# A change to a kernel

A Trainium2 kernel in raw Bass. Each change is traced through the code before it is run; then its result is given, and at the end why.

## The inputs

From the reference program:

~~~python
kernel_name = 'mk_macaron_d1_jaxref_r8_de7a00'
~~~

The reference program's inputs, by name, type and shape:

~~~text
L0_attn_x: float32 [8, 256, 128]
L0_attn_w_q: float32 [128, 128]
L0_attn_w_k: float32 [128, 128]
L0_attn_w_v: float32 [128, 128]
L0_attn_w_o: float32 [128, 128]
L0_ffn_Wg: float32 [128, 8]
L0_ffn_bg: float32 [8]
L0_ffn_W1: float32 [8, 128, 512]
L0_ffn_b1: float32 [8, 512]
L0_ffn_W2: float32 [8, 512, 128]
L0_ffn_b2: float32 [8, 128]
L0_ffn_gamma: float32 [128]
L0_ffn_beta: float32 [128]
~~~

## The kernel

This version passes the check below. Parts that the changes do not touch are left out, as marked.

~~~python
from contextlib import ExitStack
import concourse.bass as bass
import numpy as np
from concourse import mybir
F32 = mybir.dt.float32
F32R = mybir.dt.float32r
U32 = mybir.dt.uint32
ALU = mybir.AluOpType
ACT = mybir.ActivationFunctionType
AX = mybir.AxisListType
P = 128
BATCH, SEQ, D = 8, 256, 128
HEADS, HD = 16, 8
EXPERTS, HID = 8, 512
LN_EPS = 1e-5
TOKENS = BATCH * SEQ
TILES = TOKENS // P
GROUP = 512
GROUPS = TOKENS // GROUP
GT = GROUP // P
CH = HID // P
STEPS = GROUPS * EXPERTS
BT = SEQ // P
HG = 4
SLOT = P // HG
TU = 16
SU = 8
SCALE = HD ** -0.5
SMALL = 9
M0, M1 = 6, 7
class Steps:
    def __init__(self, base):
        self.base, self.n = base, 0
    def up(self):
        self.n += 1
        return 1
    def now(self):
        return self.base + self.n
GATE_STEPS = 8
CLOCK_UNITS = (0, 2, 4, 9, 10, 12)
START_SCORES, START_SCORES_T = 1, 1
def build(nc, x, w1, w2, wg, bg, b1, b2, gamma, beta, watt, rope, sel, ones_at, eye, iota8, out):
    with ExitStack() as ctx:
        def sb(name, shape, dt=F32):
            return ctx.enter_context(nc.sbuf_tensor(name, shape, dt))
        def sem(name):
            return ctx.enter_context(nc.semaphore(name))
        ps = ctx.enter_context(nc.psum_tensor("ps", [P, 8, 512], F32))
        gate_rows = nc.dram_tensor("gate_rows", [2 * GROUPS, EXPERTS, GROUP], F32, kind="Internal").ap()
# ... lines 50 to 69 left out
        neg_half, euler, eps = small[:, 0, :], small[:, 1, :], small[:, 2, :]
# ... lines 71 to 84 left out
        mx = pick1[:, :, :].rearrange("p (t a) e -> p t (a e)", t=BT)
        rden = sb("rden", [P, HEADS])
# ... lines 87 to 89 left out
        ring_g = sb("ring_g", [P, CH * GROUP])
# ... lines 91 to 108 left out
        shift = ring_lo[:, 2048:3072]
# ... lines 110 to 121 left out
        consts_set, halved, eye_split = sem("consts_set"), sem("halved"), sem("eye_split")
        w_hi_done, w_split = sem("w_hi_done"), sem("w_split")
        def norm_sems(kind):
            return sem(f"{kind}_stats"), sem(f"{kind}_var_ready"), sem(f"{kind}_rstd_ready")
# ... lines 126 to 135 left out
        up_filled, gelu_done, lo_done = sem("up_filled"), sem("gelu_done"), sem("lo_done")
        down_filled, scaled, acc_done = sem("down_filled"), sem("scaled"), sem("acc_done")
        att_split, shift_zeroed, ones_set = sem("att_split"), sem("shift_zeroed"), sem("ones_set")
        a_ln_done, a_xt_filled, a_xhi_done, a_xlo_done = (
            sem("a_ln_done"), sem("a_xt_filled"), sem("a_xhi_done"), sem("a_xlo_done"))
        qk_filled, cos_done, qks_filled, sin_done, rot_ready = (
            sem("qk_filled"), sem("cos_done"), sem("qks_filled"), sem("sin_done"), sem("rot_ready"))
        v_filled, v_ready, sel_filled, qk4_ready = sem("v_filled"), sem("v_ready"), sem("sel_filled"), sem("qk4_ready")
        s_filled, max_done, shift_ready = sem("s_filled"), sem("max_done"), sem("shift_ready")
        qs_filled, qs_ready = sem("qs_filled"), sem("qs_ready")
        t_filled, exp_done = sem("t_filled"), sem("exp_done")
        pv_filled, y4_ready, yq_filled, y_ready = sem("pv_filled"), sem("y4_ready"), sem("yq_filled"), sem("y_ready")
        yt_filled, ythi_done, yt_ready, o_filled, att_done = (
            sem("yt_filled"), sem("ythi_done"), sem("yt_ready"), sem("o_filled"), sem("att_done"))
        stored = sem("stored")
        block = ctx.enter_context(nc.Block())
        def tiles(g, n=GT):
            return bass.ds(g * n, n)
        @block.sync
        def _(sp):
            def store_gates(n):
                sp.wait_ge(gt_copied, n + 1)
                sp.dma_start(gate_rows[bass.ds(n, 1), :, :].rearrange("a e n -> (a e) n"),
                             gates_t[:, :]).then_inc(gt_stored, 16)
                sp.wait_ge(gt_stored, 16 * n + 16)
            def load_gates(n, e):
                sp.dma_start(gate_b[:, e, :],
                             gate_rows[bass.ds(n, 1), e, :].broadcast_to([P, GROUP])).then_inc(gate_b_loaded[e], 16)
            def store_x(g):
                sp.wait_ge(x_done, GROUPS + g + 1)
                sp.dma_start(out[tiles(g), :, :].rearrange("t p d -> p t d"),
                             x_tok[:, tiles(g), :]).then_inc(stored, 16)
            def next_gates(phase, g):
                n = phase * GROUPS + g
                store_gates(n + 1)
                for e in range(EXPERTS):
                    sp.wait_ge(scaled, n * EXPERTS + e + 1)
                    load_gates(n + 1, e)
            sp.dma_start(x_tok[:, 0:GT, :], x[0:GT, :, :].rearrange("t p d -> p t d")).then_inc(x_loaded[0], 16)
            sp.dma_start(ident[:, :], eye).then_inc(eye_loaded, 16)
            for e in range(EXPERTS):
# ... lines 177 to 182 left out
                if e == 0:
                    for dst, src in ((wg_sb[:, :], wg), (bg_sb[:, :], bg), (b1_sb[:, :, :], b1), (b2_sb[:, :], b2),
                                     (gam[:, :], gamma), (bet[:, :], beta), (iota_sb[:, :], iota8),
                                     (rope_sb[:, :, :], rope), (shift_row[:, :], ones_at)):
                        sp.dma_start(dst, src).then_inc(small_loaded, 16)
            for phase in range(2):
                store_gates(phase * GROUPS)
                for e in range(EXPERTS):
                    if phase and e == 3:
                        sp.wait_ge(att_done, BATCH + 1)
                    load_gates(phase * GROUPS, e)
                if phase == 0:
                    next_gates(0, 0)
                    sp.wait_ge(w_split, EXPERTS)
                    sp.dma_start(sel_raw, sel).then_inc(att_loaded, 16)
                    sp.dma_start(wa_raw, watt).then_inc(att_loaded, 16)
                    with sp.Fori(1, GROUPS - 1) as g:
                        next_gates(0, g)
                else:
                    next_gates(1, 0)
                    with sp.Fori(1, GROUPS - 1) as g:
# ... lines 204 to 209 left out
        def _(gp):
            def rstd_of(norm, i, n):
                _, var_ready, rstd_ready = norm
                gp.wait_ge(var_ready, i + 1)
                gp.tensor_tensor(rstd[:, 0:n], mv[:, 0:n, 1], eps[:, 0:n], ALU.add).then_inc(rstd_ready, 1)
                gp.wait_ge(rstd_ready, 2 * i + 1)
                gp.tensor_tensor(rstd[:, 0:n], rstd[:, 0:n], neg_half[:, 0:n], ALU.pow).then_inc(rstd_ready, 1)
            def gate_exp(n):
                gp.wait_ge(gap_ready, n + 1)
                gp.tensor_tensor(e2[:, :], euler[:, :], gap[:, :], ALU.pow).then_inc(e2_ready, 1)
            def split_low(e):
                gp.wait_ge(w_hi_done, e + 1)
                gp.tensor_tensor(w_lo[:, :, e, :], w_raw[:, :, e, :], w_hi[:, :, e, :].bitcast(F32),
                                 ALU.subtract).then_inc(w_split, 1)
            def add_beta(n, g):
                gp.wait_ge(ln_done, n + 1)
                gp.tensor_tensor(x_tok[:, tiles(g), :], x_tok[:, tiles(g), :],
                                 bet[:, :].unsqueeze(1).broadcast_to([P, GT, D]), ALU.add).then_inc(beta_added, 1)
            def low_rotated(b, p):
                gp.wait_ge(rot_hi_done, b + 1)
                gp.tensor_tensor(rot_lo[:, p, :, :], rot, rot_hi[:, p, :, :].bitcast(F32),
                                 ALU.subtract).then_inc(rot_ready, 1)
            def body(phase, g, first=False, last=False):
                n = phase * GROUPS + g
                for e in range(EXPERTS):
                    if e:
                        gp.wait_ge(scaled, n * EXPERTS + e + 1)
                        gp.wait_ge(acc_done, n * EXPERTS + e)
                        gp.tensor_tensor(acc[:, :], acc[:, :], tmp[:, e % 2, :], ALU.add).then_inc(acc_done, 1)
                    if first and e + 4 < EXPERTS:
                        split_low(e + 4)
                    if e == 0 and not (isinstance(g, int) and g == 0):
                        rstd_of(post_norm, n - 1, GT)
                    if e == 1 and not last:
                        rstd_of(pre_norm, n + 1, GT)
                    if e == 3:
                        add_beta(n, g)
                    if e == 5 and not last:
                        gate_exp(n + 1)
                    if last and phase == 0:
                        if e in (1, 3):
                            rstd_of(att_norm, e // 2, BT)
                        if e == 6:
                            low_rotated(0, 0)
                        if e == 7:
                            low_rotated(1, 1)
                if last:
                    rstd_of(post_norm, n, GT)
            def batch(b, p, norm, more):
                if more:
                    low_rotated(b + 2, p)
                if norm:
                    rstd_of(att_norm, b + 3, BT)
            gp.memset(neg_half[:, :], -0.5).then_inc(consts_set, 1)
            gp.memset(euler[:, :], float(np.exp(1.0))).then_inc(consts_set, 1)
            gp.memset(eps[:, :], LN_EPS).then_inc(consts_set, 1)
            gp.wait_ge(consts_set, 3)
            rstd_of(pre_norm, 0, GT)
            gp.wait_ge(small_loaded, 16 * SMALL)
            gp.tensor_scalar(bet[:, :], bet[:, :], 0.5, None, ALU.mult).then_inc(halved, 1)
            gp.tensor_scalar(gam[:, :], gam[:, :], 0.5, None, ALU.mult).then_inc(halved, 1)
            gp.wait_ge(halved, 2)
            split_low(0)
            gate_exp(0)
            split_low(1)
            split_low(2)
            split_low(3)
            body(0, 0, first=True)
            with gp.Fori(1, GROUPS - 1) as g:
                body(0, g)
            body(0, GROUPS - 1, last=True)
            rstd_of(att_norm, 2, BT)
            batch(0, 0, True, True)
            with gp.Fori(0, 2) as i:
                batch(2 * i + 1, 1, True, True)
                batch(2 * i + 2, 0, True, True)
            batch(5, 1, False, True)
            rstd_of(pre_norm, GROUPS, GT)
            gate_exp(GROUPS)
            body(1, 0)
            with gp.Fori(1, GROUPS - 1) as g:
                body(1, g)
            body(1, GROUPS - 1, last=True)
        @block.tensor
        def _(pe):
            def pass3(out_ap, wh, wl, vh, vl, start=True, stop=True):
                pe.matmul(out_ap, wh, vh, start=start, stop=False)
                pe.matmul(out_ap, wh, vl, start=False, stop=False)
                return pe.matmul(out_ap, wl, vh, start=False, stop=stop)
            def transpose_x(n, bank=M0):
                pe.wait_ge(ln_done, n + 1)
                for t in range(GT):
                    mm = pe.transpose(ps[:, bank, t * P:(t + 1) * P], xn[:, t, :], ident[:, :])
                mm.then_inc(xt_filled, 1)
            def router(n, bank=M1):
                pe.wait_ge(xt_copied, n + 1)
                for t in range(GT):
                    mm = pe.matmul(ps[:, bank, t * EXPERTS:(t + 1) * EXPERTS], x_t[:, t * P:(t + 1) * P],
                                   wg_sb[:, :], start=True, stop=True)
                mm.then_inc(logits_filled, 1)
            def transpose_gates(n, bank=M1):
                pe.wait_ge(gates_ready, n + 1)
                for t in range(GT):
                    mm = pe.transpose(ps[0:EXPERTS, bank, t * P:(t + 1) * P], gates[:, t, :], ident[:, :])
                mm.then_inc(gt_filled, 1)
            def base(n, g):
                pe.wait_ge(gt_copied, n + 1)
                cols = bass.ds(g * GROUP, GROUP)
                pe.matmul(ps[:, M0, :], b2_sb[:, :], gates_t[:, :], start=True, stop=False)
                pe.matmul(ps[:, M0, :], ident_r[:, :], x_hi[:, cols], start=False, stop=False)
                pe.matmul(ps[:, M0, :], ident_r[:, :], x_lo[:, cols], start=False, stop=True).then_inc(base_filled, 1)
            def up(n, g, e, split=False):
# ... lines 322 to 326 left out
                cols = bass.ds(g * GROUP, GROUP)
                for c in range(CH):
                    if not (isinstance(s, int) and s == 0):
                        pe.wait_ge(gelu_done, (s - 1) * CH + c + 1)
                    w = slice(c * P, (c + 1) * P)
                    pass3(ps[:, c, :], w_hi[:, 0, e, w], w_lo[:, 0, e, w], x_hi[:, cols], x_lo[:, cols])\
                        .then_inc(up_filled, 1)
            def down(n, e):
                s = n * EXPERTS + e
                if not (isinstance(s, int) and s < 2):
                    pe.wait_ge(scaled, s - 1)
                for c in range(CH):
                    pe.wait_ge(lo_done, s * CH + c + 1)
                    w = slice(c * P, (c + 1) * P)
                    mm = pass3(ps[:, 4 + e % 2, :], w_hi[:, 1, e, w], w_lo[:, 1, e, w],
                               g_hi[:, e % 2, c, :], g_lo[:, e % 2, c, :], c == 0, c == CH - 1)
                mm.then_inc(down_filled, 1)
            def transpose_out(n, bank=M1):
                pe.wait_ge(acc_done, EXPERTS * (n + 1))
                for t in range(GT):
                    mm = pe.transpose(ps[:, bank, t * P:(t + 1) * P], acc[:, t * P:(t + 1) * P], ident[:, :])
                mm.then_inc(tail_filled, 1)
            def a_transpose_x(b):
                pe.wait_ge(a_ln_done, b + 1)
                for t in range(BT):
                    mm = pe.transpose(ps[:, M1, t * P:(t + 1) * P], xn[:, t, :], ident[:, :])
                mm.then_inc(a_xt_filled, 1)
            def project(p, first_w):
                for m in range(2):
                    mm = pass3(ps[:, M0, m * SEQ:(m + 1) * SEQ], wa_hi[:, first_w + m, :], wa_lo[:, first_w + m, :],
                               ax_hi[:, p, :], ax_lo[:, p, :])
                return mm
            def qk(b, p):
                pe.wait_ge(a_xlo_done, b + 1)
                project(p, 0).then_inc(qk_filled, 1)
            def qk_swapped(b, p):
                pe.wait_ge(cos_done, b + 1)
                project(p, 2).then_inc(qks_filled, 1)
            def values(b, p):
                for t in range(BT):
                    rows = slice(t * P, (t + 1) * P)
                    mm = pass3(ps[:, M0, rows], ax_hi[:, p, rows], ax_lo[:, p, rows], wa_hi[:, 4, :], wa_lo[:, 4, :])
                mm.then_inc(v_filled, 1)
            def start_attention(e):
                if e == 3:
                    a_transpose_x(0)
                if e == 5:
                    pe.wait_ge(att_split, 3)
                    qk(0, 0)
                    a_transpose_x(1)
                if e == 6:
                    qk_swapped(0, 0)
                if e == 7:
                    pe.wait_ge(sin_done, 1)
                    qk(1, 1)
            def body(phase, g, first=False, last=False):
                n = phase * GROUPS + g
                for e in range(EXPERTS):
                    down(n, e)
                    if e + 2 < EXPERTS:
                        up(n, g, e + 2, first)
                    elif not last:
                        up(n + 1, g + 1, e + 2 - EXPERTS)
                    if not last:
                        if e == 3:
                            transpose_x(n + 1)
                        if e == 4:
                            router(n + 1)
                        if e == 6:
                            transpose_gates(n + 1)
                        if e == 7:
                            base(n + 1, g + 1)
                    elif phase == 0:
                        start_attention(e)
                if phase or not last:
                    transpose_out(n)
            def first_head():
                transpose_x(0)
                pe.wait_ge(small_loaded, 16 * SMALL)
                router(0)
                up(0, 0, 0, True)
                transpose_gates(0)
                base(0, 0)
                up(0, 0, 1, True)
            def second_head():
                pe.wait_ge(gt_copied, GROUPS + 1)
                up(GROUPS, 0, 0)
                base(GROUPS, 0)
                up(GROUPS, 0, 1)
            def place(b, p, g):
                if g == 0:
                    pe.wait_ge(rot_ready, b + 1)
                for m in range(2):
                    o = ps[:, M1 - g % 2, m * SEQ:(m + 1) * SEQ]
                    pe.matmul(o, sel_r[:, 2 * m, g, :], rot_hi[:, p, m, :], start=True, stop=False)
                    mm = pe.matmul(o, sel_r[:, 2 * m + 1, g, :], rot_lo[:, p, m, :], start=False, stop=True)
                mm.then_inc(sel_filled, 1)
            def keep_clock(bank, times):
                for _ in range(times):
                    pe.matmul(ps[:, bank, :], ident_r[:, :], sel_r[:, 0, :, :], start=True, stop=True)
            def scores(b, p, *us):
                for u in us:
                    pair, t, jp = u // 4, u // 2 % 2, u % 2
                    pe.wait_ge(max_done, SU * b + u + 1)
                    if u % 4 == 0:
                        pe.wait_ge(qk4_ready, 4 * b + 2 * pair + 2)
                    if isinstance(b, int) and b == 0:
                        keep_clock(2 * (u % 2), START_SCORES)
                    for gg in range(2):
                        for jj in range(2):
                            r = slice(SLOT * (2 * jp + jj), SLOT * (2 * jp + jj + 1))
                            mm = pe.matmul(ps[:, 2 * (u % 2) + jj, gg * SEQ:(gg + 1) * SEQ],
                                           qk4[r, p, 2 * pair + gg, 0, t * P:(t + 1) * P],
                                           qk4[r, p, 2 * pair + gg, 1, :], start=True, stop=True)
                    mm.then_inc(s_filled, 1)
            def place_shifted(b, p, pair):
                pe.wait_ge(shift_ready, 2 * b + pair + 1)
# ... lines 444 to 454 left out
                mm.then_inc(qs_filled, 1)
            def scores_t(b, p, *us):
                for u in us:
                    pair, t, j = u // 8, u // 4 % 2, u % 4
# ... lines 459 to 469 left out
            def weigh(b, p, pair, *parts):
                if 0 in parts:
                    pe.wait_ge(exp_done, TU * b + 8 * pair + 8 + 2)
                for part in parts:
                    gg, t = part // 2, part % 2
                    for j in range(4):
                        h = 4 * (2 * pair + gg) + j
                        mm = pe.matmul(ps[SLOT * j:SLOT * (j + 1), M0 + pair, gg * SEQ:(gg + 1) * SEQ],
                                       v4[:, p, t, h, :], prob[:, 8 * pair + 4 * t + j, gg * SEQ:(gg + 1) * SEQ],
                                       start=(t == 0), stop=(t == BT - 1))
                if 3 in parts:
                    mm.then_inc(pv_filled, 1)
            def turn_y(b, t):
                pe.wait_ge(y4_ready, 2 * b + 2)
                for g in range(HG):
                    mm = pe.transpose(ps[:, M1 - t, g * P:(g + 1) * P], y4[:, g, t * P:(t + 1) * P], ident[:, :])
                mm.then_inc(yq_filled, 1)
            def transpose_y(b):
                pe.wait_ge(y_ready, 2 * b + 2)
                for t in range(BT):
                    mm = pe.transpose(ps[:, M1, t * P:(t + 1) * P], y_tok[:, t, :], ident[:, :])
                mm.then_inc(yt_filled, 1)
            def project_out(b):
                pe.wait_ge(yt_ready, b + 1)
                for t in range(BT):
                    rows = slice(t * P, (t + 1) * P)
                    mm = pass3(ps[:, M1, rows], yt_hi[:, rows], yt_lo[:, rows], wa_hi[:, 5, :], wa_lo[:, 5, :])
                mm.then_inc(o_filled, 1)
            def batch(b, p, tail=True, place_next=True, project_next=True):
                q, last = 1 - p, not place_next
                if place_next:
                    if tail:
                        pe.wait_ge(att_done, b)
                    pe.wait_ge(qs_ready, 2 * b + 1)
                    place(b + 1, q, 0)
# ... lines 505 to 523 left out
                else:
                    pe.wait_ge(att_done, b)
                if project_next:
                    a_transpose_x(b + 2)
# ... lines 528 to 590 left out
            def attention():
                place(0, 0, 0)
                qk_swapped(1, 1)
                pe.wait_ge(sin_done, 2)
                place(0, 0, 1)
                transpose_out(GROUPS - 1, 3)
                pe.wait_ge(qk4_ready, 1)
                place(0, 0, 2)
                scores(0, 0, 0)
                pe.wait_ge(qk4_ready, 2)
                place(0, 0, 3)
                pe.wait_ge(post_ready, GROUPS)
                scores(0, 0, 1)
                pe.wait_ge(ones_set, 1)
                pe.wait_ge(qk4_ready, 4)
                values(0, 0)
                scores(0, 0, 2, 3, 4)
                pe.wait_ge(shift_zeroed, 1)
                place_shifted(0, 0, 0)
                scores(0, 0, 5, 6, 7)
                batch(0, 0, tail=False)
                with pe.Fori(0, 2) as i:
                    batch(2 * i + 1, 1)
                    batch(2 * i + 2, 0)
                batch(5, 1)
                batch(6, 0, project_next=False)
                batch(7, 1, place_next=False, project_next=False)
                pe.wait_ge(att_done, BATCH)
                weigh(BATCH - 1, 1, 1, 0, 1, 2, 3)
                turn_y(BATCH - 1, 0)
                turn_y(BATCH - 1, 1)
                transpose_y(BATCH - 1)
                project_out(BATCH - 1)
# ... lines 624 to 637 left out
        def _(act):
            def copy_x(n, g, bank=M0):
                act.wait_ge(xt_filled, n + 1)
                act.activation(x_t[:, :], ps[:, bank, :], ACT.Copy)
                act.activation(x_hi[:, bass.ds(g * GROUP, GROUP)], ps[:, bank, :], ACT.Copy).then_inc(xt_copied, 1)
            def copy_gates(n, bank=M1):
                act.wait_ge(gt_filled, n + 1)
                if not (isinstance(n, int) and n == 0):
                    act.wait_ge(gt_stored, 16 * n)
                act.activation(gates_t[:, :], ps[0:EXPERTS, bank, :], ACT.Copy).then_inc(gt_copied, 1)
            def gelu(n, e):
                s = n * EXPERTS + e
                if not (isinstance(s, int) and s < 2):
                    act.wait_ge(down_filled, s - 1)
                for c in range(CH):
                    act.wait_ge(up_filled, s * CH + c + 1)
                    act.activation(g_hi[:, e % 2, c, :], ps[:, c, :], ACT.Gelu, bias=b1_sb[:, e, c:c + 1])
                    if not (isinstance(s, int) and s == 0):
                        act.wait_ge(lo_done, (s - 1) * CH + c + 1)
                    act.activation(g_full[:, c, :], ps[:, c, :], ACT.Gelu, bias=b1_sb[:, e, c:c + 1])\
                        .then_inc(gelu_done, 1)
            def a_copy_x(b, p):
                act.wait_ge(a_xt_filled, b + 1)
                act.activation(ax_hi[:, p, :], ps[:, M1, 0:SEQ], ACT.Copy).then_inc(a_xhi_done, 1)
            def body(phase, g, last=False):
                n = phase * GROUPS + g
                for e in range(EXPERTS):
                    if e + 2 < EXPERTS:
                        gelu(n, e + 2)
                    elif not last:
                        gelu(n + 1, e + 2 - EXPERTS)
                    if not last:
                        if e == 3:
                            copy_x(n + 1, g + 1)
                        if e == 6:
                            copy_gates(n + 1)
                    elif phase == 0 and e in (3, 5):
                        a_copy_x(e // 2 - 1, e // 2 - 1)
            def copy_values(b, p):
                act.wait_ge(v_filled, b + 1)
                act.activation(v4[:, p, :, :, 0:HD],
                               ps[:, M0, 0:SEQ].rearrange("p (t h c) -> p t h c", t=BT, h=HEADS),
                               ACT.Copy).then_inc(v_ready, 1)
            def copy_placed(b, p, g):
                act.wait_ge(sel_filled, 4 * b + g + 1)
                act.activation(qk4[:, p, g, :, :], ps[:, M1 - g % 2, :].rearrange("p (m n) -> p m n", m=2),
                               ACT.Identity, bias=shift_row[:, :]).then_inc(qk4_ready, 1)
            def copy_shifted(b, pair):
                act.wait_ge(qs_filled, 2 * b + pair + 1)
                act.activation(qs4[:, 2 * pair:2 * pair + 2, :],
                               ps[:, M1 - pair, :].rearrange("p (g n) -> p g n", g=2), ACT.Copy).then_inc(qs_ready, 1)
            def exps(b, *us):
                for u in us:
                    act.wait_ge(t_filled, TU * b + u + 1)
                    act.activation(prob[:, u, :], ps[:, 4 + u % 2, :], ACT.Exp, scale=SCALE).then_inc(exp_done, 1)
            def copy_weighed(b, pair):
                act.wait_ge(pv_filled, 2 * b + pair + 1)
                act.activation(y4[:, 2 * pair:2 * pair + 2, :],
                               ps[:, M0 + pair, :].rearrange("p (g n) -> p g n", g=2), ACT.Copy).then_inc(y4_ready, 1)
            def copy_y(b):
                act.wait_ge(yt_filled, b + 1)
                act.activation(yt_hi, ps[:, M1, 0:SEQ], ACT.Copy).then_inc(ythi_done, 1)
            def batch(b, p, tail=True, place_next=True, project_next=True):
                q, last = 1 - p, not place_next
                if place_next:
                    copy_placed(b + 1, q, 0)
                    copy_placed(b + 1, q, 1)
                exps(b, 0, 1)
                if place_next:
                    copy_placed(b + 1, q, 2)
                copy_shifted(b, 1)
                exps(b, 2)
                if place_next:
                    copy_placed(b + 1, q, 3)
                exps(b, 3)
                if project_next:
                    a_copy_x(b + 2, p)
                exps(b, 4, 5, 6, 7)
                if tail:
                    copy_weighed(b - 1, 1)
                exps(b, 8)
                if last:
                    copy_x(GROUPS, 0, 2)
                exps(b, 9)
                if place_next:
                    copy_values(b + 1, q)
                exps(b, 10)
                if place_next:
                    copy_shifted(b + 1, 0)
                exps(b, 11)
                if tail:
                    copy_y(b - 1)
                exps(b, 12, 13)
                copy_weighed(b, 0)
                exps(b, 14, 15)
                if last:
                    copy_gates(GROUPS, 3)
            def attention():
                copy_placed(0, 0, 0)
                copy_placed(0, 0, 1)
                copy_placed(0, 0, 2)
                copy_placed(0, 0, 3)
                copy_values(0, 0)
                copy_shifted(0, 0)
                batch(0, 0, tail=False)
                with act.Fori(0, 2) as i:
                    batch(2 * i + 1, 1)
                    batch(2 * i + 2, 0)
                batch(5, 1)
                batch(6, 0, project_next=False)
                batch(7, 1, place_next=False, project_next=False)
                copy_weighed(BATCH - 1, 1)
                copy_y(BATCH - 1)
            act.wait_ge(small_loaded, 16 * SMALL)
            copy_x(0, 0)
            gelu(0, 0)
            copy_gates(0)
            gelu(0, 1)
            with act.Fori(0, GROUPS - 1) as g:
                body(0, g)
            body(0, GROUPS - 1, last=True)
            act.sem_inc(exp_done, 2)
            act.wait_ge(ones_set, 1)
            act.wait_ge(att_split, 3)
            attention()
            gelu(GROUPS, 0)
            gelu(GROUPS, 1)
            body(1, 0)
            with act.Fori(1, GROUPS - 1) as g:
                body(1, g)
            body(1, GROUPS - 1, last=True)
        @block.vector
        def _(vec):
            def norm_stats(src, count, norm, i):
                stats_done, var_ready, _ = norm
                for t in range(count):
                    vec.bn_stats(stats[:, t, :], src(t)).then_inc(stats_done, 1)
                vec.wait_ge(stats_done, (i + 1) * count)
                vec.memset(pad, 0.0)
                for t in range(count):
                    aggr = vec.bn_aggr(mv[:, t, :], stats[:, t, :])
                aggr.then_inc(var_ready, 1)
            def norm_apply(dst, src, count, norm, i):
                _, var_ready, rstd_ready = norm
                vec.wait_ge(var_ready, i + 1)
                vec.wait_ge(rstd_ready, 2 * i + 2)
                for t in range(count):
                    last = vec.tensor_scalar(dst(t), src(t), mv[:, t, 0:1], rstd[:, t:t + 1],
                                             ALU.subtract, ALU.mult)
                return last
            def x_tile(g, t, n):
                return x_tok[:, bass.ds(g * n + t, 1), :].rearrange("p a d -> p (a d)")
            def norm_in(g, n, stats_part=True, apply_part=True):
                if stats_part:
                    norm_stats(lambda t: x_tile(g, t, GT), GT, pre_norm, n)
                if apply_part:
                    norm_apply(lambda t: xn[:, t, :], lambda t: x_tile(g, t, GT), GT, pre_norm, n)\
                        .then_inc(ln_done, 1)
            def low_x(n, g, bank=M0):
                vec.wait_ge(xt_copied, n + 1)
                cols = bass.ds(g * GROUP, GROUP)
                vec.tensor_tensor(x_lo[:, cols], ps[:, bank, :], x_hi[:, cols].bitcast(F32),
                                  ALU.subtract).then_inc(xlo_done, 1)
            def gating(n, first_part=True, second_part=True, bank=M1):
                iota_b = iota_sb[:, :].unsqueeze(1).broadcast_to([P, GT, EXPERTS])
                if first_part:
                    at = Steps(n * GATE_STEPS)
                    vec.wait_ge(logits_filled, n + 1)
                    vec.tensor_tensor(logits[:, :, :], ps[:, bank, 0:GT * EXPERTS].rearrange("p (t e) -> p t e", t=GT),
                                      bg_sb[:, :].unsqueeze(1).broadcast_to([P, GT, EXPERTS]),
                                      ALU.add).then_inc(gate_steps, at.up())
                    vec.wait_ge(gate_steps, at.now())
                    vec.memset(pad, 0.0)
                    for t in range(GT):
                        op = vec.max(top[:, t, :], logits[:, t, :])
                    op.then_inc(gate_steps, at.up())
                    vec.wait_ge(gate_steps, at.now())
                    vec.tensor_tensor(gap, top[:, :, 1], top[:, :, 0], ALU.subtract).then_inc(gap_ready, 1)
                    for t in range(GT):
                        op = vec.max_index(top_at[:, t, :], top[:, t, :], logits[:, t, :])
                    op.then_inc(gate_steps, at.up())
                    vec.wait_ge(gate_steps, at.now())
                    vec.tensor_copy(top_f[:, :, :], top_at[:, :, 0:2]).then_inc(gate_steps, at.up())
                    vec.wait_ge(gate_steps, at.now())
                    vec.tensor_tensor(pick1[:, :, :], iota_b, top_f[:, :, 0:1].broadcast_to([P, GT, EXPERTS]),
                                      ALU.is_equal)
                    vec.tensor_tensor(gates[:, :, :], iota_b, top_f[:, :, 1:2].broadcast_to([P, GT, EXPERTS]),
                                      ALU.is_equal)
                if second_part:
                    at = Steps(n * GATE_STEPS + 4)
                    vec.wait_ge(e2_ready, n + 1)
                    vec.tensor_scalar(share2[:, :], e2, 1.0, None, ALU.add).then_inc(gate_steps, at.up())
                    vec.wait_ge(gate_steps, at.now())
                    vec.reciprocal(share1, share2[:, :]).then_inc(gate_steps, at.up())
                    vec.wait_ge(gate_steps, at.now())
                    vec.tensor_tensor(share2[:, :], e2, share1, ALU.mult).then_inc(gate_steps, at.up())
                    vec.tensor_tensor(pick1[:, :, :], pick1[:, :, :],
                                      share1.unsqueeze(2).broadcast_to([P, GT, EXPERTS]), ALU.mult)
                    vec.wait_ge(gate_steps, at.now())
                    vec.tensor_tensor(gates[:, :, :], gates[:, :, :],
                                      share2[:, :].unsqueeze(2).broadcast_to([P, GT, EXPERTS]),
                                      ALU.mult).then_inc(gate_steps, at.up())
                    vec.wait_ge(gate_steps, at.now())
                    vec.tensor_tensor(gates[:, :, :], gates[:, :, :], pick1[:, :, :], ALU.add).then_inc(gates_ready, 1)
                    assert 4 + at.n == GATE_STEPS
            def scale_out(n, e):
                s = n * EXPERTS + e
                vec.wait_ge(down_filled, s + 1)
                vec.wait_ge(gate_b_loaded[e], 16 * n + 16)
                if not (isinstance(s, int) and s < 2):
                    vec.wait_ge(acc_done, s - 1)
                vec.tensor_tensor(tmp[:, e % 2, :], ps[:, 4 + e % 2, :], gate_b[:, e, :],
                                  ALU.mult).then_inc(scaled, 1)
                if e == 0:
                    vec.wait_ge(scaled, s + 1)
                    vec.wait_ge(base_filled, n + 1)
                    vec.tensor_tensor(acc[:, :], ps[:, M0, :], tmp[:, 0, :], ALU.add).then_inc(acc_done, 1)
            def low_g(n, e):
                s = n * EXPERTS + e
                for c in range(CH):
                    vec.wait_ge(gelu_done, s * CH + c + 1)
                    vec.tensor_tensor(g_lo[:, e % 2, c, :], g_full[:, c, :], g_hi[:, e % 2, c, :].bitcast(F32),
                                      ALU.subtract).then_inc(lo_done, 1)
            def finish(g, n, stats_part=True, apply_part=True, bank=M1):
                if stats_part:
                    vec.wait_ge(tail_filled, n + 1)
                    norm_stats(lambda t: ps[:, bank, t * P:(t + 1) * P], GT, post_norm, n)
                if apply_part:
                    norm_apply(lambda t: post[:, t, :], lambda t: ps[:, bank, t * P:(t + 1) * P],
                               GT, post_norm, n).then_inc(post_ready, 1)
                    vec.wait_ge(post_ready, n + 1)
                    vec.tensor_tensor(post[:, :, :], post[:, :, :], gam[:, :].unsqueeze(1).broadcast_to([P, GT, D]),
                                      ALU.mult).then_inc(scaled_post, 1)
                    vec.wait_ge(scaled_post, n + 1)
                    vec.wait_ge(beta_added, n + 1)
                    vec.tensor_tensor(x_tok[:, tiles(g), :], x_tok[:, tiles(g), :], post[:, :, :],
                                      ALU.add).then_inc(x_done, 1)
            def split_high(e):
                vec.wait_ge(w_loaded[e], 32)
                vec.tensor_copy(w_hi[:, :, e, :], w_raw[:, :, e, :]).then_inc(w_hi_done, 1)
            def a_norm(b, stats_part=True, apply_part=True):
                if stats_part:
                    norm_stats(lambda t: x_tile(b, t, BT), BT, att_norm, b)
                if apply_part:
                    norm_apply(lambda t: xn[:, t, :], lambda t: x_tile(b, t, BT), BT, att_norm, b)\
                        .then_inc(a_ln_done, 1)
            def a_low_x(b, p):
                vec.wait_ge(a_xhi_done, b + 1)
                vec.tensor_tensor(ax_lo[:, p, :], ps[:, M1, 0:SEQ], ax_hi[:, p, :].bitcast(F32),
                                  ALU.subtract).then_inc(a_xlo_done, 1)
            def rotate_cos(b):
                vec.wait_ge(qk_filled, b + 1)
                vec.tensor_tensor(t_cos, ps[:, M0, :].rearrange("p (m n) -> p m n", m=2),
                                  rope_sb[:, 0:1, :].broadcast_to([P, 2, SEQ]), ALU.mult).then_inc(cos_done, 1)
            def rotate_sin(b, p):
                vec.wait_ge(qks_filled, b + 1)
                vec.tensor_tensor(t_sin, ps[:, M0, :].rearrange("p (m n) -> p m n", m=2),
                                  rope_sb[:, 1:2, :].broadcast_to([P, 2, SEQ]), ALU.mult).then_inc(sin_done, 1)
                vec.wait_ge(sin_done, b + 1)
                if not (isinstance(b, int) and b == 0):
                    vec.wait_ge(rot_ready, b)
                vec.tensor_tensor(rot, t_cos, t_sin, ALU.add).then_inc(rot_sum, 1)
                vec.wait_ge(rot_sum, b + 1)
                vec.tensor_copy(rot_hi[:, p, :, :], rot).then_inc(rot_hi_done, 1)
            def start_attention(e):
                if e == 0:
                    vec.wait_ge(att_loaded, 32)
                    vec.tensor_copy(sel_r[:, :, :, :].rearrange("p a g m -> p (a g m)"), sel_raw)\
                        .then_inc(att_split, 1)
                if e == 1:
                    vec.wait_ge(x_done, GROUPS - 1)
                    a_norm(0, apply_part=False)
                if e == 2:
                    a_norm(0, stats_part=False)
                    wa_flat = wa_hi[:, :, :].rearrange("p a m -> p (a m)")
                    vec.tensor_copy(wa_flat, wa_raw).then_inc(att_split, 1)
                    vec.wait_ge(att_split, 2)
                    vec.tensor_tensor(wa_lo[:, :, :].rearrange("p a m -> p (a m)"), wa_raw,
                                      wa_flat.bitcast(F32), ALU.subtract).then_inc(att_split, 1)
                if e == 3:
                    a_norm(1, apply_part=False)
                if e == 4:
                    a_low_x(0, 0)
                    a_norm(1, stats_part=False)
                if e == 5:
                    rotate_cos(0)
                if e == 6:
                    rotate_sin(0, 0)
                    a_low_x(1, 1)
                    vec.wait_ge(lo_done, GROUPS * EXPERTS * CH)
                    vec.memset(ring_g[:, :], 1.0).then_inc(ones_set, 1)
                if e == 7:
                    vec.memset(shift.bitcast(F32), 0.0).then_inc(shift_zeroed, 1)
                    rotate_cos(1)
            def body(phase, g, first=False, last=False):
                n = phase * GROUPS + g
                for e in range(EXPERTS):
                    scale_out(n, e)
                    if e == 6 and not last:
                        gating(n + 1, first_part=False)
                    if e + 2 < EXPERTS:
                        low_g(n, e + 2)
                    elif not last:
                        low_g(n + 1, e + 2 - EXPERTS)
                    if first and e + 4 < EXPERTS:
                        split_high(e + 4)
                    behind = not (isinstance(g, int) and g == 0)
                    if e == 0 and behind:
                        finish(g - 1, n - 1, apply_part=False)
                    if e == 1 and behind:
                        finish(g - 1, n - 1, stats_part=False)
                    if not last:
                        if e == 1:
                            if first:
                                for later in x_loaded[1:]:
                                    vec.wait_ge(later, 16)
                            norm_in(g + 1, n + 1, apply_part=False)
                        if e == 2:
                            norm_in(g + 1, n + 1, stats_part=False)
                        if e == 4:
                            low_x(n + 1, g + 1)
                        if e == 5:
                            gating(n + 1, second_part=False)
                    elif phase == 0:
                        start_attention(e)
                if last and phase == 0:
                    rotate_sin(1, 1)
                if last:
                    finish(g, n, bank=M1 if phase else 3)
            def first_head():
                norm_in(0, 0)
                split_high(0)
                low_x(0, 0)
                split_high(1)
                split_high(2)
                vec.wait_ge(small_loaded, 16 * SMALL)
                gating(0)
                split_high(3)
                low_g(0, 0)
                low_g(0, 1)
            def maxima(b, *us):
                for u in us:
                    pair, t, jp = u // 4, u // 2 % 2, u % 2
                    vec.wait_ge(s_filled, SU * b + u + 1)
                    vec.tensor_reduce(
                        mx[:, t, :].rearrange("p (r g j) -> p r j g", r=2, g=2)[:, pair, 2 * jp:2 * jp + 2, :],
                        ps[:, 2 * (u % 2):2 * (u % 2) + 2, :].rearrange("p j (g n) -> p j g n", g=2),
                        AX.X, ALU.max).then_inc(max_done, 1)
            def negate(b, pair):
                vec.wait_ge(max_done, SU * b + 4 * pair + 4 + 2)
                vec.tensor_scalar(shift_v[:, :, 8 * pair:8 * pair + 8, 24:25].rearrange("p t h c -> p t (h c)"),
                                  mx[:, :, 8 * pair:8 * pair + 8], -1.0, None, ALU.mult).then_inc(shift_ready, 1)
            def divide(b, t):
                vec.wait_ge(yq_filled, 2 * b + t + 1)
                heads = ps[:, M1 - t, :].rearrange("p (h c) -> p h c", h=HEADS)
                if t == 1 or not (isinstance(b, int) and b == 0):
                    vec.wait_ge(y_ready, 2 * b + t)
                vec.reciprocal(rden[:, :], heads[:, :, HD]).then_inc(rden_ready, 1)
                vec.wait_ge(rden_ready, 2 * b + t + 1)
                vec.tensor_tensor(y_tok[:, t, :].rearrange("p (h c) -> p h c", h=HEADS), heads[:, :, 0:HD],
                                  rden[:, :].unsqueeze(2).broadcast_to([P, HEADS, HD]),
                                  ALU.mult).then_inc(y_ready, 1)
            def low_y(b):
                vec.wait_ge(ythi_done, b + 1)
                vec.tensor_tensor(yt_lo, ps[:, M1, 0:SEQ], yt_hi.bitcast(F32), ALU.subtract).then_inc(yt_ready, 1)
            def add_attention(b):
                vec.wait_ge(o_filled, b + 1)
                vec.tensor_tensor(x_tok[:, tiles(b, BT), :], ps[:, M1, 0:SEQ].rearrange("p (t d) -> p t d", t=BT),
                                  x_tok[:, tiles(b, BT), :], ALU.add).then_inc(att_done, 1)
            def batch(b, p, tail=True, place_next=True, project_next=True, norm=True):
                last = not place_next
                if place_next:
                    maxima(b + 1, 0, 1)
                if project_next:
                    a_low_x(b + 2, p)
                if place_next:
                    maxima(b + 1, 2)
                if project_next:
                    rotate_cos(b + 2)
                if place_next:
                    maxima(b + 1, 3)
                    negate(b + 1, 0)
                if project_next:
                    rotate_sin(b + 2, p)
                if place_next:
                    maxima(b + 1, 4)
                if norm:
                    a_norm(b + 3, apply_part=False)
                if last:
                    norm_in(0, GROUPS)
                if tail:
                    divide(b - 1, 0)
                if place_next:
                    maxima(b + 1, 5)
                if last:
                    low_x(GROUPS, 0, 2)
                if tail:
                    divide(b - 1, 1)
                if last:
                    gating(GROUPS, second_part=False, bank=3)
                if place_next:
                    maxima(b + 1, 6)
                if norm:
                    a_norm(b + 3, stats_part=False)
                if tail:
                    low_y(b - 1)
                if place_next:
                    maxima(b + 1, 7)
                    negate(b + 1, 1)
                if tail:
                    add_attention(b - 1)
                if last:
                    gating(GROUPS, first_part=False)
            def attention():
                a_norm(2)
                maxima(0, 0, 1, 2, 3)
                negate(0, 0)
                maxima(0, 4, 5, 6, 7)
                negate(0, 1)
                batch(0, 0, tail=False)
                with vec.Fori(0, 2) as i:
                    batch(2 * i + 1, 1)
                    batch(2 * i + 2, 0)
                batch(5, 1, norm=False)
                batch(6, 0, project_next=False, norm=False)
                batch(7, 1, place_next=False, project_next=False, norm=False)
                divide(BATCH - 1, 0)
                divide(BATCH - 1, 1)
                low_y(BATCH - 1)
                add_attention(BATCH - 1)
            vec.wait_ge(eye_loaded, 16)
            vec.tensor_copy(ident_r[:, :], ident[:, :]).then_inc(eye_split, 1)
            vec.wait_ge(x_loaded[0], 16)
            first_head()
            body(0, 0, first=True)
            with vec.Fori(1, GROUPS - 1) as g:
                body(0, g)
            body(0, GROUPS - 1, last=True)
            vec.sem_inc(max_done, 2)
            vec.sem_inc(att_done, 1)
            attention()
            low_g(GROUPS, 0)
            low_g(GROUPS, 1)
            body(1, 0)
            with vec.Fori(1, GROUPS - 1) as g:
                body(1, g)
            body(1, GROUPS - 1, last=True)
def shape_constants():
    pair = np.arange(HD // 2, dtype=np.float32)
    angle = np.power(np.float32(10000.0), np.float32(2.0) * pair / np.float32(HD)).astype(np.float32)
    theta = (np.arange(SEQ, dtype=np.float32)[:, None] * angle[None, :]).astype(np.float32)
    cos, sin = np.cos(theta).astype(np.float32), np.sin(theta).astype(np.float32)
    rope = np.zeros((P, 2, SEQ), np.float32)
    for c in range(P):
        rope[c, 0] = cos[:, c % HD // 2]
        rope[c, 1] = sin[:, c % HD // 2] * (1 if c % 2 else -1)
    sel = np.zeros((P, 4, HG, P), np.float32)
    parts = ((0, 2), (1,), (0, 1), (2,))
    for kind, eights in enumerate(parts):
        for h in range(HEADS):
            g, j = h // 4, h % 4
            for r in eights:
                for c in range(HD):
                    sel[HD * h + c, kind, g, SLOT * j + HD * r + c] = 1.0
    ones_at = np.zeros((P, 1), np.float32)
    ones_at[24::SLOT] = 1.0
    iota8 = np.ascontiguousarray(np.broadcast_to(np.arange(EXPERTS, dtype=np.float32), (P, EXPERTS)))
    return dict(rope=rope, sel=sel.reshape(P, -1), ones_at=ones_at, eye=np.eye(P, dtype=np.float32), iota8=iota8)
def kernel(L0_attn_x, L0_attn_w_q, L0_attn_w_k, L0_attn_w_v, L0_attn_w_o, L0_ffn_Wg, L0_ffn_bg, L0_ffn_W1,
           L0_ffn_b1, L0_ffn_W2, L0_ffn_b2, L0_ffn_gamma, L0_ffn_beta):
    import concourse.bacc as bacc
    from concourse.bass_utils import run_bass_kernel_spmd
    def rows(a):
        a = np.asarray(a)
        return np.ascontiguousarray(np.broadcast_to(a, (P,) + a.shape))
# ... lines 1113 to 1115 left out
    arrays = dict(
        x=np.asarray(L0_attn_x).reshape(TILES, P, D),
        w1=w1.transpose(1, 0, 2),
        w2=w2.reshape(EXPERTS, CH, P, D).transpose(2, 0, 1, 3).reshape(P, EXPERTS, HID),
        wg=np.asarray(L0_ffn_Wg),
        bg=rows(L0_ffn_bg),
        b1=np.asarray(L0_ffn_b1).reshape(EXPERTS, CH, P).transpose(2, 0, 1),
        b2=np.asarray(L0_ffn_b2),
        gamma=rows(L0_ffn_gamma),
# ... lines 1125 to 1130 left out
    args = {n: nc.dram_tensor(n, a.shape, mybir.dt.from_np(a.dtype), kind="ExternalInput").ap()
            for n, a in arrays.items()}
    args["out"] = nc.dram_tensor("out", (TILES, P, D), F32, kind="ExternalOutput").ap()
# ... lines 1134 to 1137 left out
~~~

## The check

Each version is built for the chip and then run in the instruction-level simulator with its race detector on. The run must end, and the outputs must be finite and agree with the reference within bounds. A version can fail by a data race, a semaphore race, a deadlock, NaN or inf, wrong values, a read of memory that it has not written, or a refusal by the build. The simulator fills memory that was never written with NaN and refuses most reads of bytes that still belong to an earlier tile.

## Change 1, to the kernel above

~~~diff
--- before.py
+++ after.py
@@ -279,6 +279,10 @@
                 body(0, g)
             body(0, GROUPS - 1, last=True)
             rstd_of(att_norm, 2, BT)
+            gp.wait_ge(lo_done, GROUPS * EXPERTS * CH)
+            gp.memset(ring_g[:, :], 1.0).then_inc(ones_set, 1)
+            gp.wait_ge(down_filled, GROUPS * EXPERTS)
+            gp.memset(shift.bitcast(F32), 0.0).then_inc(shift_zeroed, 1)
             batch(0, 0, True, True)
             with gp.Fori(0, 2) as i:
                 batch(2 * i + 1, 1, True, True)
@@ -737,6 +741,7 @@
                 copy_placed(0, 0, 1)
                 copy_placed(0, 0, 2)
                 copy_placed(0, 0, 3)
+                act.wait_ge(ones_set, 1)
                 copy_values(0, 0)
                 copy_shifted(0, 0)
                 batch(0, 0, tail=False)
@@ -748,6 +753,8 @@
                 batch(7, 1, place_next=False, project_next=False)
                 copy_weighed(BATCH - 1, 1)
                 copy_y(BATCH - 1)
+            act.wait_ge(consts_set, 3)
+            act.activation(rden[:, 0:GT], neg_half, ACT.Gelu)
             act.wait_ge(small_loaded, 16 * SMALL)
             copy_x(0, 0)
             gelu(0, 0)
@@ -757,7 +764,6 @@
                 body(0, g)
             body(0, GROUPS - 1, last=True)
             act.sem_inc(exp_done, 2)
-            act.wait_ge(ones_set, 1)
             act.wait_ge(att_split, 3)
             attention()
             gelu(GROUPS, 0)
@@ -899,6 +905,14 @@
                 vec.tensor_tensor(rot, t_cos, t_sin, ALU.add).then_inc(rot_sum, 1)
                 vec.wait_ge(rot_sum, b + 1)
                 vec.tensor_copy(rot_hi[:, p, :, :], rot).then_inc(rot_hi_done, 1)
+            def maxima(b, *us):
+                for u in us:
+                    pair, t, jp = u // 4, u // 2 % 2, u % 2
+                    vec.wait_ge(s_filled, SU * b + u + 1)
+                    vec.tensor_reduce(
+                        mx[:, t, :].rearrange("p (r g j) -> p r j g", r=2, g=2)[:, pair, 2 * jp:2 * jp + 2, :],
+                        ps[:, 2 * (u % 2):2 * (u % 2) + 2, :].rearrange("p j (g n) -> p j g n", g=2),
+                        AX.X, ALU.max).then_inc(max_done, 1)
             def start_attention(e):
                 if e == 0:
                     vec.wait_ge(att_loaded, 32)
@@ -924,10 +938,7 @@
                 if e == 6:
                     rotate_sin(0, 0)
                     a_low_x(1, 1)
-                    vec.wait_ge(lo_done, GROUPS * EXPERTS * CH)
-                    vec.memset(ring_g[:, :], 1.0).then_inc(ones_set, 1)
                 if e == 7:
-                    vec.memset(shift.bitcast(F32), 0.0).then_inc(shift_zeroed, 1)
                     rotate_cos(1)
             def body(phase, g, first=False, last=False):
                 n = phase * GROUPS + g
@@ -962,8 +973,11 @@
                         start_attention(e)
                 if last and phase == 0:
                     rotate_sin(1, 1)
-                if last:
-                    finish(g, n, bank=M1 if phase else 3)
+                    finish(g, n, apply_part=False, bank=3)
+                    maxima(0, 0)
+                    finish(g, n, stats_part=False, bank=3)
+                elif last:
+                    finish(g, n)
             def first_head():
                 norm_in(0, 0)
                 split_high(0)
@@ -975,14 +989,6 @@
                 split_high(3)
                 low_g(0, 0)
                 low_g(0, 1)
-            def maxima(b, *us):
-                for u in us:
-                    pair, t, jp = u // 4, u // 2 % 2, u % 2
-                    vec.wait_ge(s_filled, SU * b + u + 1)
-                    vec.tensor_reduce(
-                        mx[:, t, :].rearrange("p (r g j) -> p r j g", r=2, g=2)[:, pair, 2 * jp:2 * jp + 2, :],
-                        ps[:, 2 * (u % 2):2 * (u % 2) + 2, :].rearrange("p j (g n) -> p j g n", g=2),
-                        AX.X, ALU.max).then_inc(max_done, 1)
             def negate(b, pair):
                 vec.wait_ge(max_done, SU * b + 4 * pair + 4 + 2)
                 vec.tensor_scalar(shift_v[:, :, 8 * pair:8 * pair + 8, 24:25].rearrange("p t h c -> p t (h c)"),
@@ -1049,8 +1055,12 @@
                 if last:
                     gating(GROUPS, first_part=False)
             def attention():
-                a_norm(2)
-                maxima(0, 0, 1, 2, 3)
+                maxima(0, 1)
+                a_norm(2, apply_part=False)
+                maxima(0, 2)
+                a_norm(2, stats_part=False)
+                maxima(0, 3)
+                vec.wait_ge(shift_zeroed, 1)
                 negate(0, 0)
                 maxima(0, 4, 5, 6, 7)
                 negate(0, 1)
@@ -1069,12 +1079,12 @@
             vec.tensor_copy(ident_r[:, :], ident[:, :]).then_inc(eye_split, 1)
             vec.wait_ge(x_loaded[0], 16)
             first_head()
+            vec.sem_inc(max_done, 2)
+            vec.sem_inc(att_done, 1)
             body(0, 0, first=True)
             with vec.Fori(1, GROUPS - 1) as g:
                 body(0, g)
             body(0, GROUPS - 1, last=True)
-            vec.sem_inc(max_done, 2)
-            vec.sem_inc(att_done, 1)
             attention()
             low_g(GROUPS, 0)
             low_g(GROUPS, 1)
~~~

### Trace

1. Hunks in order.
 - gp, after `rstd_of(att_norm, 2, BT)`: two waits and two memsets, on `ring_g` (inc `ones_set`) and `shift` (inc `shift_zeroed`).
 - act `attention`: `wait_ge(ones_set, 1)` moves to just before `copy_values(0, 0)`.
 - act start: wait `consts_set` 3, then a Gelu of `neg_half` into `rden[:, 0:GT]`.
 - act: the wait on `ones_set` before `attention()` is removed.
 - vec: `maxima` is defined earlier; the memsets leave `start_attention`, with their `lo_done` wait.
 - vec `body`: phase 0 last becomes finish stats (bank 3), `maxima(0, 0)`, finish apply; phase 1 last is `finish(g, n)`.
 - vec `attention`: `maxima(0, 1)`, `a_norm(2)` stats, `maxima(0, 2)`, `a_norm(2)` apply, `maxima(0, 3)`, wait `shift_zeroed`, negate.
 - vec: `sem_inc(max_done, 2)` and `sem_inc(att_done, 1)` move ahead of `body(0, 0)`.

2. Is the new gp memset of `ring_g` ordered behind its last users? The buffer has 4*512 = 2048 words, the size of `g_full` (CH x GROUP). Its allocation views are left out, but the memset is the same bytes as before. The last phase-0 `g_full` write is the Gelu of s = 31, and vec reads it in `low_g`, which increments `lo_done` to 32*4 = 128. gp waits `lo_done` at GROUPS*EXPERTS*CH = 128, so both Gelu writes and the vec reads lie behind it. Ordered.

3. And `shift`, words 2048 to 3071 of `ring_lo`? If these are `g_lo` slot 1, vec writes them last at e = 7 and PE reads them in `down(3, 7)`. The old place sat after `scale_out(3, 7)`, which waits `down_filled` 32. The new one waits `down_filled` 32 explicitly, and `lo_done` 128 before it. One last matmul per down increments it, and the tensor-engine page of the Trainium skill states that matmuls complete in program order, so 32 means all reads of g_lo ended. A GpSimd memset into SBUF is a legal operand; PSUM is not touched.

4. Who consumes these bytes? PE waits `ones_set` 1 before `values(0, 0)` and `shift_zeroed` 1 before `place_shifted(0, 0, 0)`. On vec, `negate(0, 0)` writes column 24 of `shift_v`, formerly behind its own engine's memset; now `vec.wait_ge(shift_zeroed, 1)` stands right ahead. On act, `copy_values(0, 0)` writes `v4[..., 0:HD]` over the ones. `v4` holds 2*2*16*32 = 2048 words, fitting `ring_g`, and the moved act wait orders that write.

5. What does act lose by running four `copy_placed` before `ones_set`? They write `qk4`, 2*4*2*256 = 4096 words, too large to lie inside `ring_g`. Could it alias the expert buffers, whose views are left out? Each copy waits `sel_filled`, which comes from `place(0, 0, 0)` or later. PE issues that after `down(3, 7)`, which waits `lo_done` 128, and after `qk(1, 1)`, which waits `a_xlo_done` 2. So everything the old vec memset stood behind is also behind the new chain, except the memset itself, which only touches `ring_g`. `shift_row` is covered by `small_loaded` on act. The suspicion ends there.

6. The early `sem_inc(max_done, 2)`: `scores(0, 0, 0)` waits `max_done` 1, which used to hold PE until vec had finished bank 3. Now PE can write banks 0 and 1 (with `keep_clock` on bank 0) while vec is in `finish`. Readers of banks 0 and 1: act's Gelu of s = 31, c = 0 and 1. `down(3, 7)` waited `lo_done` 128, which follows `gelu_done`. Vec meanwhile reads bank 3, a different bank.

7. `scores(0, 0, 1)` writes banks 2 and 3, `max_done` 2 being already met. Does bank 3 still hold the post-norm input? `pe.wait_ge(post_ready, GROUPS)` precedes it, and `post_ready` 4 is incremented by the last `norm_apply` op on bank 3. The later multiply uses `post`, not PSUM. Closed.

8. Bank reuse in the maxima: scores u = 2 waits `max_done` 3 = 2 + `maxima(0, 0)`; u = 3 waits 4; u = 7 waits 8, so maxima 0 to 5 are done. The offset of 2 still means the same bank pair is free. In `negate(0, 0)` the wait is 0 + 0 + 4 + 2 = 6: four maxima. For b = 7, u = 7: 64, reached at 2 + 62. Unchanged sums.

9. Can another increment meet a wait early? All `max_done` increments come from vec, and the 2 now precede every reduce. For `att_done` the extra 1 comes early; `batch(1, 1)` on PE waits 1, met at once as before in effect, `batch(2, 0)` waits 2 = first `add_attention`, and SP waits 9. PE reaches the first such wait after `post_ready` 4 and `shift_ready`. Part of PE `batch` is left out, though the diff does not touch it.

10. Deadlock around the new order. Vec: finish stats needs `tail_filled` 4 from `transpose_out(GROUPS - 1, 3)`, which PE issues ahead of scores. `maxima(0, 0)` needs `s_filled` 1; PE needs `qk4_ready` 2, from act's first two copies, which need `sel_filled` 1 and 2 and no `ones_set`. Those places need `rot_ready` 1 and `sin_done` 2; vec ran `rotate_sin(1, 1)` before finish. Finish apply needs gp's `rstd_of(post_norm, 3)`, behind `low_rotated(1, 1)` whose `rot_hi_done` 2 is given.

11. Next: `maxima(0, 1)` needs scores 1, which needs `post_ready` 4, given by finish apply before it. `maxima(0, 2)` needs scores 2, which needs `ones_set`; gp memsets after `rstd_of(att_norm, 2)`, whose `var_ready` 3 comes from the `a_norm(2)` stats, placed before `maxima(0, 2)`. Had the stats stood after, a cycle would exist; the order here breaks it. `copy_values` on act waits `v_filled` and `ones_set`, both reachable; `shift_zeroed` follows with nothing further asked of vec. No cycle.

12. Shared `stats`, `mv`, `rstd`: post stats then post apply, then att stats then att apply; only a reduce into `mx` stands between, and `mx` is `pick1`, last used by `gating(3)` on vec. gp rewrites `rstd` for att only after the stats that follow the post apply. `xn` for `a_norm(2)` is written after `a_low_x(1, 1)`, which implies `a_transpose_x(1)` read it.

13. The Gelu into `rden`: `neg_half` is written by gp's first memset, and `consts_set` 3 needs all three. `euler[:, :]` pairs with `gap` of GT columns, so the shapes match at 4. First later use of `rden` is the `reciprocal` in `divide(0, 0)`, a full overwrite ordered far behind act's later increments. SBUF in and out are legal on ScalarE; the value is finite and unused.

14. Phase 1 last: `finish(g, n)` takes bank M1 by default, as `M1 if phase` gave. Ring buffers refilled in phase 1 come after the attention chains.

15. Forecast: nothing found breaks. The riskiest new access is `scores(0, 0, 0)` and `scores(0, 0, 1)` running beside vec's finish, the first in other banks, the second closed by `pe.wait_ge(post_ready, GROUPS)`; the tightest cycle is closed by the stats standing before `maxima(0, 2)`. The version is expected to pass, with the left-out aliases as the remaining doubt.

Verdict before the run: it passes the check (chance of passing: 87 in 100).

### Result

The version passed the check.

## Why change 1 passed

A near version deadlocked:

~~~text
DeadlockException: Deadlock detected!
simulate(): machine quiescent with 21 timeline(s) still parked — deadlock:
  core 0 I-1790: parked on SemWait { wait: SyncWait { sync_type: semaphore, id: 179, ant_name: Some("qk4_ready"), wait_mode: sem_ge_imm, wait_value: Some(1), wait_reg: None }, receive_overhead_ns: 29 }
  core 0 I-200: parked on SemWait { wait: SyncWait { sync_type: semaphore, id: 144, ant_name: Some("gt_copied"), wait_mode: sem_ge_imm, wait_value: Some(5), wait_reg: None }, receive_overhead_ns: 0 }
[cut]
~~~

From that version to this one:

~~~diff
--- before.py
+++ after.py
@@ -742,4 +742,5 @@
                 copy_placed(0, 0, 2)
                 copy_placed(0, 0, 3)
+                act.wait_ge(ones_set, 1)
                 copy_values(0, 0)
                 copy_shifted(0, 0)
@@ -764,5 +765,4 @@
             body(0, GROUPS - 1, last=True)
             act.sem_inc(exp_done, 2)
-            act.wait_ge(ones_set, 1)
             act.wait_ge(att_split, 3)
             attention()
~~~

The weakest place is where `ones_set` meets the `qk4` copies. The increment now comes from gp, after `rstd_of(att_norm, 2, BT)`, which waits for `var_ready` 3. That value comes from `a_norm(2, apply_part=False)` on vec, after `maxima(0, 0)` and `maxima(0, 1)`. Those reduces need `s_filled` 1 and 2, so PE must run two scores. PE first waits for `qk4_ready` 1 and 2, which act supplies in `copy_placed`.

In the near version act held `act.wait_ge(ones_set, 1)` ahead of `attention()`, before any `copy_placed`. The ring closes: act on gp, gp on vec, vec on PE, PE on act. The message shows the PE link, parked on `qk4_ready` at 1. The `gt_copied` 5 wait is likely downstream: that count comes from `copy_gates(GROUPS, 3)`, late in act's `attention()`.

Here the wait stands after the four copies and just before `copy_values(0, 0)`, which writes into `v4`. PE's own `ones_set` wait comes after scores 0 and 1, and the a_norm(2) stats stand before `maxima(0, 2)`, so the ring stays open. In the kernel before the change, vec did the memset in `start_attention`, ahead of every score. The code gives the rule; the message confirms it.

The trace in hindsight. The forecast was right. Steps 10 and 11 decided it: the first copies need "no `ones_set`", and the stats come before `maxima(0, 2)`. Step 11 names a cycle from misplaced stats; the near version closed a sibling cycle through act's wait, which step 10's remark excludes. Recounted: `lo_done` 4*8*4 = 128, `down_filled` 32, `negate(0, 0)` waits for 6 = 2 + four maxima, and the last score waits for 64 = 2 + 62. Steps 2 to 5 rest on left-out views of `ring_g` and `ring_lo`, step 9 on a partly unprinted PE `batch`, step 13 on the inferred width of `neg_half`. The pass settles these doubts for the simulator only; a chip run is not run.

To carry over. When a memset moves to another engine, follow the new producer's earlier waits back through every engine, and check that no consumer waits for its semaphore ahead of work that those waits need.
